# A change to a kernel

A Trainium2 kernel in raw Bass. Each change is traced through the code before it is run; then its result is given, and at the end why.

## The inputs

From the reference program:

~~~python
kernel_name = 'mk_vit_tower_d1_tok_img512_r4_b161ea'
~~~

The reference program's inputs, by name, type and shape:

~~~text
x: float32 [16, 3, 112, 112]
L0_tok_W_patch: float32 [768, 128]
L0_tok_b_patch: float32 [128]
L0_tok_pos_embed: float32 [1, 49, 128]
L0_tok_W_coord: float32 [128, 8]
L0_tok_b_coord: float32 [8]
L0_tok_W_spinor: float32 [128, 4]
L0_tok_b_spinor: float32 [4]
L0_tok_W_embed: float32 [8, 128]
L0_tok_b_embed: float32 [128]
L0_tok_ln_gamma: float32 [128]
L0_tok_ln_beta: float32 [128]
L0_tok_W_out: float32 [128, 128]
L0_tok_b_out: float32 [128]
L0_attn_Wq: float32 [128, 128]
L0_attn_bq: float32 [128]
L0_attn_Wk: float32 [128, 128]
L0_attn_bk: float32 [128]
L0_attn_Wv: float32 [128, 128]
L0_attn_bv: float32 [128]
L0_attn_gn_w: float32 [128]
L0_attn_gn_b: float32 [128]
L0_attn_gamma: float32 []
L0_ffn_Wr: float32 [128, 64]
L0_ffn_sWg: float32 [2, 128, 128]
L0_ffn_sWu: float32 [2, 128, 128]
L0_ffn_sWd: float32 [2, 128, 128]
L0_ffn_Wg: float32 [64, 128, 128]
L0_ffn_Wu: float32 [64, 128, 128]
L0_ffn_Wd: float32 [64, 128, 128]
~~~

## The kernel

This version passes the check below. Parts that the changes do not touch are left out, as marked.

~~~python
from contextlib import ExitStack
import numpy as np
import concourse.bass as bass
from concourse import mybir
ALU = mybir.AluOpType
ACT = mybir.ActivationFunctionType
AX = mybir.AxisListType
F32 = mybir.dt.float32
F32R = mybir.dt.float32r
BATCH, CHANNELS, IMG, PATCH = 16, 3, 112, 16
GRID = IMG // PATCH
SEQ = GRID * GRID
TOKENS = BATCH * SEQ
DIM = 128
PDIM = CHANNELS * PATCH * PATCH
KCHUNKS = PDIM // 128
COORD, SPINOR = 8, 4
CS = COORD + SPINOR
HEADS = 8
HD = DIM // HEADS
TILE_ROWS = 64
TILE_HEADS = TILE_ROWS // HD
EXPERTS, SHARED, TOPK = 64, 2, 6
ALL_EXPERTS = EXPERTS + SHARED
EPS = 1e-5
PAIR = 2 * SEQ
PAIRS = TOKENS // PAIR
HALF = TOKENS // 2
QUAD = PAIRS // 2
BITS = 6
SENT = 8
WCOLS = 3 * DIM
STEP = 3
ROUNDS = ALL_EXPERTS // STEP
UNITS = 2 * STEP
RING = 3
ATTN_BUFS = 3
LAG = 3
WLOADS = 6
def layout_constants():
    c128 = np.zeros((128, 256 + TILE_HEADS + 1 + 128), np.float32)
    c128[:, 0:128] = np.eye(128)
    c128[:, 128:256] = np.eye(128) - 1.0 / 128
    c128[:, 256:256 + TILE_HEADS] = np.arange(128)[:, None] // HD % TILE_HEADS == np.arange(TILE_HEADS)[None, :]
    c128[:, 256 + TILE_HEADS] = 1.0 / 128
    c128[0, 257 + TILE_HEADS:] = 1.0
    tok = np.arange(PAIR)
    same = tok[:, None] // SEQ == tok[None, :] // SEQ
    diff = tok[None, :] - tok[:, None]
    keep = same & (diff >= 0)
    cpair = np.zeros((PAIR, PAIR + 2 * BITS * PAIR), np.float32)
    cpair[:, 0:PAIR] = same
    for b in range(BITS):
        bit = (np.maximum(diff, 0) >> b) & 1
        mask = keep if b == 0 else np.ones_like(keep)
        cpair[:, PAIR * (1 + b):PAIR * (2 + b)] = bit * mask
        cpair[:, PAIR * (1 + BITS + b):PAIR * (2 + BITS + b)] = (1 - bit) * mask
    return c128, cpair
def build(nc, patches, w_patch, pos, cols, bias_cs, rows, small_w, embed_w, gamma, c128_d, cpair_d,
          experts_w, out):
    with ExitStack() as ctx:
        def sb(name, shape, dt=F32):
            return ctx.enter_context(nc.sbuf_tensor(name, shape, dt))
        def sem(name):
            return ctx.enter_context(nc.semaphore(name))
        gates_dram = nc.dram_tensor("gates_dram", [ALL_EXPERTS, TOKENS], F32, kind="Internal").ap()
        raw_w = sb("raw_w", [128, ALL_EXPERTS, WCOLS])
        c128 = sb("c128", [128, 256 + TILE_HEADS + 1 + 128])
        cpair = sb("cpair", [PAIR, PAIR * (1 + 2 * BITS)])
        colv = sb("colv", [128, 6])
        csb = sb("csb", [CS, 1])
# ... lines 72 to 76 left out
        warm = sb("warm", [1, 8])
        ident = c128[:, 0:128]
        center = c128[:, 128:256]
        head_mask = c128[:, 256:256 + TILE_HEADS]
        mean_col = c128[:, 256 + TILE_HEADS:257 + TILE_HEADS]
        first_row = c128[0:EXPERTS, 257 + TILE_HEADS:]
        same_image = cpair[:, 0:PAIR]
        b_patch, b_embed, ln_gamma, ln_beta, bq, bk = (colv[:, i:i + 1] for i in range(6))
# ... lines 85 to 88 left out
        big = sb("big", [128, (TILE_HEADS + ATTN_BUFS) * TOKENS])
        assert KCHUNKS * TOKENS + PDIM <= (TILE_HEADS + ATTN_BUFS) * TOKENS
        pat = big[:, 0:KCHUNKS * TOKENS].rearrange("p (j k t) -> p j k t", j=2, k=KCHUNKS)
        wpat = big[:, KCHUNKS * TOKENS:KCHUNKS * TOKENS + PDIM].rearrange("p (k n) -> p k n", k=KCHUNKS)
# ... lines 93 to 98 left out
        tC = sb("tC", [128, TOKENS])
# ... lines 100 to 133 left out
        ps = ctx.enter_context(nc.psum_tensor("ps", [128, 8, 512], F32))
        def wide(j, b, m=128):
            return ps[0:m, 4 * j + b, 0:HALF]
        def tall(c, b, n=DIM):
            return ps[0:PAIR, 4 * (c // QUAD) + b, (c % QUAD) * n:(c % QUAD + 1) * n]
        def talls(j, b, n=DIM):
            return ps[0:PAIR, 4 * j + b, 0:QUAD * n].rearrange("p (c n) -> p c n", n=n)
        def turned(c, bank, m=128):
            return ps[0:m, bank, (c % QUAD) * PAIR:(c % QUAD + 1) * PAIR]
        def qs(j):
            return slice(j * QUAD, (j + 1) * QUAD)
        def hs(j):
            return slice(j * HALF, (j + 1) * HALF)
        def pr(c):
            return slice(c * PAIR, (c + 1) * PAIR)
        in_w = sem("in_w")
        in_patch = [[sem(f"in_patch{j}{p}") for p in range(KCHUNKS // 2)] for j in range(2)]
        in_small = sem("in_small")
        in_const = sem("in_const")
        in_experts = [sem(f"in_experts{g}") for g in range(WLOADS)]
        gates_stored = sem("gates_stored")
        gate_in = [sem(f"gate_in{u}") for u in range(UNITS)]
        out_stored = sem("out_stored")
        p_embed = sem("p_embed")
        p_cs = sem("p_cs")
        p_man = sem("p_man")
        p_center = sem("p_center")
        p_bias = sem("p_bias")
        p_h = sem("p_h")
        p_turn1 = sem("p_turn1")
        p_q = sem("p_q")
        p_k = sem("p_k")
        p_v = sem("p_v")
# ... lines 167 to 175 left out
        a_warm = sem("a_warm")
        a_cs = sem("a_cs")
        a_man = sem("a_man")
        a_bq = sem("a_bq")
        a_sq = sem("a_sq")
        a_turn1 = sem("a_turn1")
        a_q = sem("a_q")
        a_k = sem("a_k")
        a_gmean = sem("a_gmean")
        a_gsq = sem("a_gsq")
        a_xhi = sem("a_xhi")
        a_y2T = sem("a_y2T")
        a_exp = sem("a_exp")
        a_gate_bc = sem("a_gate_bc")
        g_prep = sem("g_prep")
        g_pow = [sem(f"g_pow{i}") for i in range(3)]
        a_gsd = sem("a_gsd")
        g_res = sem("g_res")
        g_ones = sem("g_ones")
        g_sumres = sem("g_sumres")
        g_half = sem("g_half")
        v_prep = sem("v_prep")
        v_x = sem("v_x")
        v_cs = sem("v_cs")
        v_q = sem("v_q")
        v_h = sem("v_h")
        v_norm2 = sem("v_norm2")
        g_wt = sem("g_wt")
        v_enh = sem("v_enh")
        v_xc = sem("v_xc")
        v_bias = sem("v_bias")
        v_var = [sem(f"v_var{i}") for i in range(3)]
        v_norm = sem("v_norm")
        v_v = sem("v_v")
        v_mask = sem("v_mask")
        v_gsum = sem("v_gsum")
# ... lines 212 to 237 left out
        gu_cols, dn_cols = slice(0, 2 * DIM), slice(2 * DIM, WCOLS)
        def raw(e, cols):
            if isinstance(e, int):
                return raw_w[:, e, cols]
            return raw_w[:, bass.ds(e, 1), cols].rearrange("p o n -> p (o n)")
        block = ctx.enter_context(nc.Block())
        def at_least(eng, s, value):
            if isinstance(value, int) and value <= 0:
                return
            eng.wait_ge(s, value)
        @block.sync
        def _(sp):
            sp.dma_start(wpat, w_patch).then_inc(in_w, 16)
            for j in range(2):
                for p in range(KCHUNKS // 2):
                    sp.dma_start(pat[:, j, 2 * p:2 * p + 2, :], patches[:, j, 2 * p:2 * p + 2, :]).then_inc(in_patch[j][p], 16)
                if j == 0:
                    sp.dma_start(colv[:], cols).then_inc(in_small, 16)
                    sp.dma_start(posT[:], pos).then_inc(in_small, 16)
                    sp.dma_start(csb[:], bias_cs).then_inc(in_small, 16)
                    sp.dma_start(smallw[:], small_w).then_inc(in_small, 16)
                    sp.dma_start(embw[:], embed_w).then_inc(in_small, 16)
            sp.dma_start(c128[:], c128_d).then_inc(in_const, 16)
            sp.dma_start(rowv[:], rows.broadcast_to([PAIR, 4, DIM])).then_inc(in_const, 16)
            sp.dma_start(gam[:, 0:1], gamma.broadcast_to([PAIR, 1])).then_inc(in_const, 16)
            sp.dma_start(cpair[:], cpair_d).then_inc(in_const, 16)
            n = ALL_EXPERTS // WLOADS
            for g in range(WLOADS):
                sp.dma_start(raw_w[:, g * n:(g + 1) * n, :], experts_w[:, g * n:(g + 1) * n, :]).then_inc(in_experts[g], 16)
            def load_gate(e, u):
                sp.dma_start(gate_bc[:, u % STEP, hs(u // STEP)], gates_dram[bass.ds(e, 1), hs(u // STEP)].broadcast_to(
                    [128, HALF])).then_inc(gate_in[u], 16)
            def next_gate(t, u):
                sp.wait_ge(gated_ready, UNITS * t - UNITS + u + 1)
                load_gate(STEP * t + u % STEP, u)
            for j in range(2):
                sp.wait_ge(v_gateT, j + 1)
                sp.dma_start(gates_dram[SHARED:, hs(j)], gateT[:, hs(j)]).then_inc(gates_stored, 16)
                sp.wait_ge(gates_stored, 16 * (j + 1))
                if j == 0:
                    for u in range(SHARED):
                        next_gate(1, u)
            for u in range(SHARED, UNITS):
                next_gate(1, u)
            with sp.Fori(2, ROUNDS) as t:
                for u in range(UNITS):
                    next_gate(t, u)
            for j in range(2):
                sp.wait_ge(fin_ready, j + 1)
                sp.dma_start(out[:, hs(j)], tC[:, hs(j)]).then_inc(out_stored, 16)
            sp.wait_ge(out_stored, 32)
        @block.gpsimd
        def _(pool):
            steps = [0]
            def link(ins):
                steps[0] += 1
                ins.then_inc(pool_chain, 1)
                pool.wait_ge(pool_chain, steps[0])
# ... lines 296 to 304 left out
            def inverse_root(stage, j):
                pool.wait_ge(v_var[stage], j + 1)
                nc.gpsimd.tensor_tensor(rstd[:, stage, qs(j)], var_eps[:, stage, qs(j)], half_neg[:],
                                        ALU.pow).then_inc(g_pow[stage], 1)
            gh = HEADS * QUAD
            def shifted_residual(j):
                pool.wait_ge(v_norm, j + 1)
                nc.gpsimd.tensor_tensor(h_tok[:, qs(j), :], h_tok[:, qs(j), :],
                                        gn_b.unsqueeze(1).broadcast_to([PAIR, QUAD, DIM]), ALU.add).then_inc(g_res, 1)
            def group_gain(j):
                pool.wait_ge(v_cen, j + 1)
                nc.gpsimd.tensor_tensor(weighted[:, qs(j), :], n_tok[:, qs(j), :],
                                        gn_w.unsqueeze(1).broadcast_to([PAIR, QUAD, DIM]), ALU.mult).then_inc(g_wt, 1)
            def residual_sum(j):
                pool.wait_ge(v_norm2, j + 1)
                nc.gpsimd.tensor_tensor(h_tok[:, qs(j), :], h_tok[:, qs(j), :], n_tok[:, qs(j), :],
                                        ALU.add).then_inc(g_sumres, 1)
# ... lines 322 to 327 left out
            def gated_unit(t, u, first=False):
                n, k, e = UNITS * t + u, u % RING, u % STEP
                if not first:
                    pool.wait_ge(gate_in[u], 16 * t)
                elif e >= SHARED:
                    pool.wait_ge(a_gate_bc, u // STEP + 1)
                pool.wait_ge(silu_ready, n + 1)
                at_least(pool, hid_ready, n - RING + 1)
                nc.gpsimd.tensor_tensor(gated[:, k, :], silu[:, k, :], gate_bc[:, e, hs(u // STEP)],
                                        ALU.mult).then_inc(gated_ready, 1)
# ... lines 338 to 352 left out
        def _(act):
            def copy(out_ap, in_ap, s):
                nc.scalar.activation(out_ap, in_ap, ACT.Copy).then_inc(s, 1)
            act.wait_ge(in_small, 80)
            brought = [0]
            def bring_table(function):
                i = brought[0]
                brought[0] += 1
                nc.scalar.activation(warm[:, i:i + 1], csb[0:1, :], function).then_inc(a_warm, 1)
            bring_table(ACT.Square)
            def spinor_square(j):
                act.wait_ge(p_cs, j + 1)
                nc.scalar.activation(cs_sq[:, hs(j)], wide(j, 1, CS), ACT.Square, bias=csb[:, 0:1]).then_inc(a_cs, 1)
            def manifold(j):
                act.wait_ge(p_man, 2 * j + 1)
                nc.scalar.activation(tB[:, hs(j)], wide(j, 2), ACT.Identity, bias=b_embed).then_inc(a_man, 1)
            def centred_square(j):
                act.wait_ge(p_center, j + 1)
                act.wait_ge(v_enh, j + 1)
                nc.scalar.activation(tB[:, hs(j)], wide(j, 0), ACT.Square).then_inc(a_sq, 1)
            def masked_query(j):
                act.wait_ge(p_q, j + 1)
                for h in range(TILE_HEADS // 2):
                    ins = nc.scalar.activation(q_one[:, h, hs(j)], wide(j, 0), ACT.Identity, bias=bq_mask[:, h:h + 1],
                                               scale=head_mask[:, h:h + 1])
                ins.then_inc(a_q, 1)
            def keys(j):
                act.wait_ge(p_k, j + 1)
                nc.scalar.activation(tB[:, hs(j)], wide(j, 1), ACT.Identity, bias=bk).then_inc(a_k, 1)
            def turned_input(j):
                act.wait_ge(p_turn1, j + 1)
                copy(tA[:, hs(j)], wide(j, 3), a_turn1)
            spinor_square(0)
# ... lines 386 to 389 left out
            centred_square(1)
            act.wait_ge(in_const, 64)
            nc.scalar.activation(bq_mask[:], head_mask, ACT.Copy, scale=bq).then_inc(a_bq, 1)
            act.wait_ge(a_bq, 1)
            for j in range(2):
                turned_input(j)
# ... lines 396 to 399 left out
            def group_mean(j):
                act.wait_ge(p_gmean, j + 1)
                nc.scalar.activation(g_mean[:, j * gh:(j + 1) * gh], ps[0:PAIR, 4 * j, 0:gh], ACT.Copy,
                                     scale=1.0 / (SEQ * HD)).then_inc(a_gmean, 1)
            def group_square(j):
                act.wait_ge(v_cen, j + 1)
                nc.scalar.activation(v_tok[:, qs(j), :], n_tok[:, qs(j), :], ACT.Square).then_inc(a_gsq, 1)
            def group_root(j):
                act.wait_ge(v_gvar, j + 1)
                nc.scalar.activation(g_mean[:, j * gh:(j + 1) * gh], g_sum[:, j * gh:(j + 1) * gh],
                                     ACT.Sqrt).then_inc(a_gsd, 1)
            def normalised(j):
                act.wait_ge(p_turn2, j + 1)
                copy(tB[:, hs(j)], wide(j, 3), a_y2T)
                copy(x_hi[:, hs(j)], wide(j, 3), a_xhi)
            def router_exp(j):
                act.wait_ge(v_logit, j + 1)
                nc.scalar.activation(prob[:, qs(j), 0:EXPERTS], gate[:, qs(j), :], ACT.Exp).then_inc(a_exp, 1)
            def gate_up_hi(t, e):
                at_least(act, up_ready, UNITS * t - UNITS + STEP + e + 1)
                nc.scalar.activation(w_hi[:, e, gu_cols], raw(STEP * t + e, gu_cols), ACT.Copy).then_inc(gu_hi_ready, 1)
            def down_hi(t, e):
                at_least(act, down_done, UNITS * t - UNITS + STEP + e + 1)
                nc.scalar.activation(w_hi[:, e, dn_cols], raw(STEP * t + e, dn_cols), ACT.Copy).then_inc(dn_hi_ready, 1)
            def unit_silu(n, k):
                act.wait_ge(gate_ready, n + 1)
                at_least(act, gated_ready, n - RING + 1)
                nc.scalar.activation(silu[:, k, :], ps[:, 2 * k, 0:HALF], ACT.Silu).then_inc(silu_ready, 1)
            def hidden_hi(n, k):
                act.wait_ge(hid_ready, n + 1)
                at_least(act, down_done, n - RING + 1)
                nc.scalar.activation(hid_hi[:, k, :], ps[:, 2 * k + 1, 0:HALF], ACT.Copy).then_inc(hid_hi_ready, 1)
            def gates_spread(j):
                act.wait_ge(p_spread, j + 1)
                copy(gate_bc[:, SHARED, hs(j)], wide(1, 3), a_gate_bc)
            act.wait_ge(in_experts[0], 16)
            for e in range(STEP):
                gate_up_hi(0, e)
# ... lines 438 to 458 left out
            for g in range(1, WLOADS):
                act.wait_ge(in_experts[g], 16)
            def rounds(t, units, last=False):
                for u in units:
                    n = UNITS * t + u
                    unit_silu(n, u % RING)
                    hidden_hi(n - 1, (u - 1) % RING)
                    if u < STEP:
                        down_hi(t, u)
                    elif not last:
                        gate_up_hi(t + 1, u - STEP)
            unit_silu(5, 2)
            hidden_hi(2, 2)
            gate_up_hi(1, 0)
            gates_spread(1)
            hidden_hi(3, 0)
            gate_up_hi(1, 1)
            hidden_hi(4, 1)
            gate_up_hi(1, 2)
            with act.Fori(1, ROUNDS - 1) as t:
                rounds(t, range(UNITS))
            rounds(ROUNDS - 1, range(UNITS), True)
            hidden_hi(UNITS * ROUNDS - 1, RING - 1)
        @block.vector
        def _(dve):
            steps = [0]
            def link(ins):
                steps[0] += 1
                ins.then_inc(dve_chain, 1)
                dve.wait_ge(dve_chain, steps[0])
            dve.wait_ge(in_small, 80)
            nc.vector.tensor_scalar(w_og[:], w_out, ln_gamma, None, ALU.mult).then_inc(v_prep, 1)
            nc.vector.tensor_copy(beta_bc[:], ln_beta.broadcast_to([128, PAIR])).then_inc(v_prep, 1)
            def embed(j):
                dve.wait_ge(p_embed, j + 1)
                nc.vector.scalar_tensor_tensor(
                    out=tA[:, hs(j)].rearrange("p (b s) -> p b s", s=SEQ),
                    in0=wide(j, 0).rearrange("p (b s) -> p b s", s=SEQ), scalar=b_patch,
                    in1=posT[:].unsqueeze(1).broadcast_to([128, BATCH // 2, SEQ]),
                    op0=ALU.add, op1=ALU.add).then_inc(v_x, 1)
            def coordinates(j):
                dve.wait_ge(a_cs, j + 1)
                nc.vector.tensor_scalar(cs_val[:, hs(j)], wide(j, 1, CS), csb[:, 0:1], None, ALU.add).then_inc(v_cs, 1)
            def enhance(j):
                dve.wait_ge(a_man, j + 1)
                dve.wait_ge(p_man, 2 * j + 2)
                link(nc.vector.tensor_tensor(tC[:, hs(j)], wide(j, 3), tB[:, hs(j)], ALU.mult))
                nc.vector.tensor_tensor(tC[:, hs(j)], tC[:, hs(j)], tA[:, hs(j)], ALU.add).then_inc(v_enh, 1)
            def centred(j):
                dve.wait_ge(a_sq, j + 1)
                nc.vector.tensor_copy(tA[:, hs(j)], wide(j, 0)).then_inc(v_xc, 1)
            def output_bias():
                dve.wait_ge(in_const, 64)
                dve.wait_ge(p_bias, 1)
                nc.vector.tensor_tensor(out_bias[:], ps[0:PAIR, 3, 0:DIM], b_out, ALU.add).then_inc(v_bias, 1)
            def enhanced_variance(j):
                dve.wait_ge(p_h, j + 1)
                nc.vector.tensor_scalar(var_eps[:, 0, qs(j)], ps[0:PAIR, 4 * j + 2, 0:QUAD], EPS, None,
                                        ALU.add).then_inc(v_var[0], 1)
            def hidden_state(j):
                dve.wait_ge(v_bias, 1)
                dve.wait_ge(g_pow[0], j + 1)
                for c in range(j * QUAD, (j + 1) * QUAD):
                    last = nc.vector.scalar_tensor_tensor(out=h_tok[:, c, :], in0=tall(c, 1), scalar=rstd[:, 0, c:c + 1],
                                                          in1=out_bias[:], op0=ALU.mult, op1=ALU.add)
                last.then_inc(v_h, 1)
            def row_stats(stage, j):
                for c in range(j * QUAD, (j + 1) * QUAD):
                    last = nc.vector.bn_stats(stat[:, c, :], h_tok[:, c, :])
                link(last)
                for c in range(j * QUAD, (j + 1) * QUAD):
                    last = nc.vector.bn_aggr(mv[:, c, :], stat[:, c, :])
                link(last)
                nc.vector.tensor_scalar(var_eps[:, stage, qs(j)], mv[:, qs(j), 1], EPS, None, ALU.add).then_inc(v_var[stage], 1)
            def first_stats(j):
                dve.wait_ge(v_h, j + 1)
                row_stats(1, j)
            def row_norm(stage, j, s):
                dve.wait_ge(g_pow[stage], j + 1)
                for c in range(j * QUAD, (j + 1) * QUAD):
                    last = nc.vector.tensor_scalar(n_tok[:, c, :], h_tok[:, c, :], mv[:, c, 0:1],
                                                   rstd[:, stage, c:c + 1], ALU.subtract, ALU.mult)
                last.then_inc(s, 1)
            def decay_matrix(bits):
                dve.wait_ge(g_gam, 1)
                for b in bits:
                    bit = cpair[:, PAIR * (1 + b):PAIR * (2 + b)]
                    nbit = cpair[:, PAIR * (1 + BITS + b):PAIR * (2 + BITS + b)]
                    link(nc.vector.scalar_tensor_tensor(out=decay[:] if b == 0 else dfac[:], in0=bit,
                                                        scalar=gam[:, b:b + 1], in1=nbit, op0=ALU.mult, op1=ALU.add))
                    if b:
                        link(nc.vector.tensor_tensor(decay[:], decay[:], dfac[:], ALU.mult))
            def masked_queries(j):
                dve.wait_ge(a_q, j + 1)
                for h in range(TILE_HEADS // 2, TILE_HEADS):
                    ins = nc.vector.tensor_scalar(q_one[:, h, hs(j)], wide(j, 0), head_mask[:, h:h + 1],
                                                  bq_mask[:, h:h + 1], ALU.mult, ALU.add)
                ins.then_inc(v_q, 1)
            def values(j):
                dve.wait_ge(p_v, j + 1)
                nc.vector.tensor_tensor(v_tok[:, qs(j), :], talls(j, 2), bv.unsqueeze(1).broadcast_to([PAIR, QUAD, DIM]),
                                        ALU.add).then_inc(v_v, 1)
            def decayed(c):
                for g in range(2):
                    dve.wait_ge(p_score, 2 * c + g + 1)
                    if c >= ATTN_BUFS:
                        dve.wait_ge(p_attn, c - ATTN_BUFS + 1)
                    w = HEADS // 2
                    nc.vector.tensor_tensor(
                        attn[:, c % ATTN_BUFS, g * HALF:(g + 1) * HALF].rearrange("p (h q) -> p h q", h=w),
                        ps[0:PAIR, score_bank(c, g), 0:HALF].rearrange("p (h q) -> p h q", h=w),
                        decay[:].unsqueeze(1).broadcast_to([PAIR, w, PAIR]), ALU.mult).then_inc(v_mask, 1)
            gh = HEADS * QUAD
            def by_head(ap):
                return ap.rearrange("p c (h d) -> p (c h) d", d=HD)
            def over_head(t, j):
                return t[:, j * gh:(j + 1) * gh].unsqueeze(2).broadcast_to([PAIR, gh, HD])
            def group_sum(j):
                dve.wait_ge(p_attn, QUAD * (j + 1))
                nc.vector.tensor_reduce(g_sum[:, j * gh:(j + 1) * gh], by_head(talls(j, 1)), AX.X,
                                        ALU.add).then_inc(v_gsum, 1)
            def group_center(j):
                dve.wait_ge(a_gmean, j + 1)
                nc.vector.tensor_tensor(by_head(n_tok[:, qs(j), :]), by_head(talls(j, 1)), over_head(g_mean, j),
                                        ALU.subtract).then_inc(v_cen, 1)
            def group_squares(j):
                dve.wait_ge(a_gsq, j + 1)
                nc.vector.tensor_reduce(g_sum[:, j * gh:(j + 1) * gh], by_head(v_tok[:, qs(j), :]),
                                        AX.X, ALU.add).then_inc(v_gsum, 1)
            def group_var(j):
                dve.wait_ge(p_gvar, j + 1)
                nc.vector.tensor_scalar(g_sum[:, j * gh:(j + 1) * gh], ps[0:PAIR, 4 * j + 2, 0:gh], 1.0 / (SEQ * HD), EPS,
                                        ALU.mult, ALU.add).then_inc(v_gvar, 1)
            def group_root(j):
                v, m, r = (t[:, j * gh:(j + 1) * gh] for t in (g_sum, g_mean, g_rstd))
                dve.wait_ge(a_gsd, j + 1)
                link(nc.vector.reciprocal(r, m))
                link(nc.vector.tensor_tensor(m, r, r, ALU.mult))
                link(nc.vector.scalar_tensor_tensor(out=m, in0=m, scalar=-0.5, in1=v, op0=ALU.mult, op1=ALU.mult))
                link(nc.vector.scalar_tensor_tensor(out=r, in0=m, scalar=1.5, in1=r, op0=ALU.add, op1=ALU.mult))
            def group_apply(j):
                dve.wait_ge(g_wt, j + 1)
                dve.wait_ge(g_res, j + 1)
                link(nc.vector.tensor_tensor(by_head(weighted[:, qs(j), :]), by_head(weighted[:, qs(j), :]),
                                             over_head(g_rstd, j), ALU.mult))
                nc.vector.tensor_tensor(h_tok[:, qs(j), :], h_tok[:, qs(j), :], weighted[:, qs(j), :],
                                        ALU.add).then_inc(v_h2, 1)
                dve.wait_ge(v_h2, j + 1)
                row_stats(2, j)
            def input_lo(j):
                dve.wait_ge(a_xhi, j + 1)
                nc.vector.tensor_tensor(x_lo[:, hs(j)], wide(j, 3), x_hi[:, hs(j)].bitcast(F32),
                                        ALU.subtract).then_inc(v_xlo, 1)
            over_experts = [PAIR, QUAD, EXPERTS]
            def over(i, j):
                return r_stat[:, i, qs(j)].unsqueeze(2).broadcast_to(over_experts)
            def router_max(j):
                dve.wait_ge(p_logit, j + 1)
                link(nc.vector.tensor_reduce(r_stat[:, 0, qs(j)], talls(j, 2, EXPERTS), AX.X, ALU.max))
                nc.vector.tensor_tensor(gate[:, qs(j), :], talls(j, 2, EXPERTS), over(0, j), ALU.subtract).then_inc(v_logit, 1)
            def router_top(j):
                probs = prob[:, qs(j), 0:EXPERTS]
                dve.wait_ge(a_exp, j + 1)
                link(nc.vector.tensor_reduce(r_stat[:, 1, qs(j)], probs, AX.X, ALU.add))
                link(nc.vector.reciprocal(r_stat[:, 2, qs(j)], r_stat[:, 1, qs(j)]))
                dve.wait_ge(g_prep, 1)
                nc.vector.tensor_tensor(probs, probs, over(2, j), ALU.mult).then_inc(v_prob, 1)
            def router_pick(j):
                dve.wait_ge(v_prob, j + 1)
                for c in range(j * QUAD, (j + 1) * QUAD):
                    last = nc.vector.max(top8[:, c, :], prob[:, c, :])
                link(last)
                link(nc.vector.memset(top8[:, qs(j), TOPK:], -1.0))
                for c in range(j * QUAD, (j + 1) * QUAD):
                    last = nc.vector.match_replace(repl[:, c, :], top8[:, c, :], prob[:, c, :], -2.0)
                last.then_inc(v_pick, 1)
            def router_gates(j):
                probs = prob[:, qs(j), 0:EXPERTS]
                dve.wait_ge(v_pick, j + 1)
                link(nc.vector.tensor_reduce(r_stat[:, 0, qs(j)], top8[:, qs(j), 0:TOPK], AX.X, ALU.add))
                link(nc.vector.reciprocal(r_stat[:, 3, qs(j)], r_stat[:, 0, qs(j)]))
                link(nc.vector.scalar_tensor_tensor(out=gate[:, qs(j), :], in0=repl[:, qs(j), 0:EXPERTS], scalar=-1.5,
                                                    in1=probs, op0=ALU.is_lt, op1=ALU.mult))
                nc.vector.tensor_tensor(gate[:, qs(j), :], gate[:, qs(j), :], over(3, j), ALU.mult).then_inc(v_gate, 1)
            def gates_turned(j):
                dve.wait_ge(p_gateT, j + 1)
                nc.vector.tensor_copy(gateT[:, hs(j)], ps[0:EXPERTS, 7, 0:HALF]).then_inc(v_gateT, 1)
            def gate_up_lo(t, e):
                dve.wait_ge(gu_hi_ready, STEP * t + e + 1)
                at_least(dve, up_ready, UNITS * t - UNITS + STEP + e + 1)
                nc.vector.tensor_tensor(w_lo[:, e, gu_cols], raw(STEP * t + e, gu_cols), w_hi[:, e, gu_cols].bitcast(F32),
                                        ALU.subtract).then_inc(gu_lo_ready, 1)
            def down_lo(t, e):
                dve.wait_ge(dn_hi_ready, STEP * t + e + 1)
                at_least(dve, down_done, UNITS * t - UNITS + STEP + e + 1)
                nc.vector.tensor_tensor(w_lo[:, e, dn_cols], raw(STEP * t + e, dn_cols), w_hi[:, e, dn_cols].bitcast(F32),
                                        ALU.subtract).then_inc(dn_lo_ready, 1)
            def hidden(n, k):
                dve.wait_ge(gated_ready, n + 1)
                dve.wait_ge(up_ready, n + 1)
                up = ps[:, 2 * k + 1, 0:HALF]
                nc.vector.tensor_tensor(up, up, gated[:, k, :], ALU.mult).then_inc(hid_ready, 1)
            def hidden_lo(n, k):
                dve.wait_ge(hid_hi_ready, n + 1)
                at_least(dve, down_done, n - RING + 1)
                nc.vector.tensor_tensor(hid_lo[:, k, :], ps[:, 2 * k + 1, 0:HALF], hid_hi[:, k, :].bitcast(F32),
                                        ALU.subtract).then_inc(hid_lo_ready, 1)
            embed(0)
            coordinates(0)
            decay_matrix(range(0, 3))
            enhance(0)
            embed(1)
            centred(0)
            coordinates(1)
            output_bias()
            enhanced_variance(0)
            decay_matrix(range(3, 5))
            enhance(1)
            hidden_state(0)
            centred(1)
            first_stats(0)
            decay_matrix(range(5, BITS))
            enhanced_variance(1)
            row_norm(1, 0, v_norm)
            hidden_state(1)
            first_stats(1)
            masked_queries(0)
            values(0)
            row_norm(1, 1, v_norm)
            decayed(0)
            masked_queries(1)
            values(1)
            decayed(1)
            decayed(2)
            for e in range(STEP):
                decayed(QUAD - 1 + e)
                if e == 1:
                    group_sum(0)
                gate_up_lo(0, e)
                down_lo(0, e)
            group_center(0)
# ... lines 700 to 705 left out
            group_sum(1)
            row_norm(2, 0, v_norm2)
            group_center(1)
            input_lo(0)
# ... lines 710 to 714 left out
            router_top(0)
            row_norm(2, 1, v_norm2)
            hidden(0, 0)
            hidden(1, 1)
# ... lines 719 to 730 left out
            hidden_lo(2, 2)
            def rounds(t, units, last=False):
                for u in units:
                    n = UNITS * t + u
                    first = isinstance(t, int) and t == 0
                    hidden(n, u % RING)
                    if not (first and u == STEP):
                        hidden_lo(n - 1, (u - 1) % RING)
                    if u < STEP:
                        down_lo(t, u)
                    elif not last:
                        gate_up_lo(t + 1, u - STEP)
            rounds(0, range(STEP, UNITS))
            with dve.Fori(1, ROUNDS - 1) as t:
                rounds(t, range(UNITS))
            rounds(ROUNDS - 1, range(UNITS), True)
            hidden_lo(UNITS * ROUNDS - 1, RING - 1)
            dve.wait_ge(p_sum, 1)
            for j in range(2):
                if j == 1:
                    dve.wait_ge(down_done, UNITS * ROUNDS)
                nc.vector.tensor_copy(tC[:, hs(j)], ps[:, 6 + j, 0:HALF]).then_inc(fin_ready, 1)
        @block.tensor
        def _(pe):
            mm = nc.tensor.matmul
            def keep_clock(bank, n):
                for _ in range(n):
                    mm(ps[:, bank, 0:256], ident, c128[:, 0:256], start=True, stop=True)
            def embed(j, k):
                if k % 2 == 0:
                    pe.wait_ge(in_patch[j][k // 2], 16)
                ins = mm(wide(j, 0), wpat[:, k, :], pat[:, j, k, :], start=(k == 0), stop=(k == KCHUNKS - 1))
                if k == KCHUNKS - 1:
                    ins.then_inc(p_embed, 1)
            def coordinates(j):
                pe.wait_ge(v_x, j + 1)
                mm(wide(j, 1, CS), w_cs, tA[:, hs(j)], start=True, stop=True).then_inc(p_cs, 1)
            def manifold(j):
                pe.wait_ge(v_cs, j + 1)
                mm(wide(j, 2), embw[:, 0:DIM], cs_val[:, hs(j)], start=True, stop=True).then_inc(p_man, 1)
                mm(wide(j, 3), embw[:, DIM:], cs_sq[:, hs(j)], start=True, stop=True).then_inc(p_man, 1)
            def centre(j):
                pe.wait_ge(v_enh, j + 1)
                mm(wide(j, 0), center, tC[:, hs(j)], start=True, stop=True).then_inc(p_center, 1)
            def hidden_state(j):
                pe.wait_ge(v_xc, j + 1)
                for c in range(j * QUAD, (j + 1) * QUAD):
                    mm(tall(c, 1), tA[:, pr(c)], w_og[:], start=True, stop=True)
                    ins = mm(ps[0:PAIR, 4 * j + 2, c % QUAD:c % QUAD + 1], tB[:, pr(c)], mean_col, start=True, stop=True)
                ins.then_inc(p_h, 1)
            pe.wait_ge(in_w, 16)
            for k in range(KCHUNKS):
                embed(0, k)
            pe.wait_ge(in_small, 80)
            embed(1, 0)
            embed(1, 1)
            coordinates(0)
            embed(1, 2)
            embed(1, 3)
            manifold(0)
            embed(1, 4)
            embed(1, 5)
            pe.wait_ge(in_const, 64)
            centre(0)
            pe.wait_ge(v_prep, 2)
            mm(ps[0:PAIR, 3, 0:DIM], beta_bc[:], w_out, start=True, stop=True).then_inc(p_bias, 1)
            coordinates(1)
            hidden_state(0)
            manifold(1)
            pe.wait_ge(v_bias, 1)
            keep_clock(3, F1)
            centre(1)
            keep_clock(3, F2)
            hidden_state(1)
            keep_clock(3, F3)
            def turn(j, bank, src, s, m=128):
                for c in range(j * QUAD, (j + 1) * QUAD):
                    ins = nc.tensor.transpose(turned(c, bank, m), src[:, c, :], ident[0:PAIR, 0:PAIR])
                ins.then_inc(s, 1)
            def attention_inputs(j):
                pe.wait_ge(v_norm, j + 1)
                turn(j, 4 * j + 3, n_tok, p_turn1)
                keep_clock(4 * j + 2, F4)
                pe.wait_ge(a_turn1, j + 1)
                mm(wide(j, 0), w_q, tA[:, hs(j)], start=True, stop=True).then_inc(p_q, 1)
                mm(wide(j, 1), w_k, tA[:, hs(j)], start=True, stop=True).then_inc(p_k, 1)
                for c in range(j * QUAD, (j + 1) * QUAD):
                    ins = mm(tall(c, 2), tA[:, pr(c)], w_v, start=True, stop=True)
                ins.then_inc(p_v, 1)
            def scores(c):
                j = c // QUAD
                if c % QUAD == 0:
                    pe.wait_ge(v_v, j + 1)
                    pe.wait_ge(v_q, j + 1)
                    pe.wait_ge(a_k, j + 1)
                for g in range(2):
                    i = 2 * (c % QUAD) + g
                    if i >= 3:
                        pe.wait_ge(v_mask, 2 * QUAD * j + i - 2)
                    if c >= 1:
                        keep_clock(score_bank(c, g), F5[g] if c < 6 else 1)
                    tile = slice(g * TILE_ROWS, (g + 1) * TILE_ROWS)
                    mm(ps[0:PAIR, score_bank(c, g), 0:HALF], tB[tile, pr(c)], q_one[tile, :, pr(c)], start=True,
                       stop=True).then_inc(p_score, 1)
            def attend(c):
                pe.wait_ge(v_mask, 2 * c + 2)
                if c >= PAIRS - 2:
                    keep_clock(6, F6)
                for h in range(HEADS):
                    ins = mm(tall(c, 1)[:, h * HD:(h + 1) * HD], attn[:, c % ATTN_BUFS, h * PAIR:(h + 1) * PAIR],
                             v_tok[:, c, h * HD:(h + 1) * HD], start=True, stop=True)
                ins.then_inc(p_attn, 1)
            def group_total(n, j, b, s):
                gh = HEADS * QUAD
                pe.wait_ge(v_gsum, n)
                mm(ps[0:PAIR, 4 * j + b, 0:gh], same_image, g_sum[:, j * gh:(j + 1) * gh], start=True, stop=True).then_inc(s, 1)
            def turn_normalised(j):
                pe.wait_ge(v_norm2, j + 1)
                turn(j, 4 * j + 3, n_tok, p_turn2)
            def logits(j):
                pe.wait_ge(a_y2T, j + 1)
                for c in range(j * QUAD, (j + 1) * QUAD):
                    ins = mm(tall(c, 2, EXPERTS), tB[:, pr(c)], w_router, start=True, stop=True)
                ins.then_inc(p_logit, 1)
            def residual(j, stop):
                pe.wait_ge(g_sumres, j + 1)
                for c in range(j * QUAD, (j + 1) * QUAD):
                    ins = mm(turned(c, 6 + j), h_tok[:, c, :], ident[0:PAIR, 0:PAIR], start=False, stop=stop,
                             skip_group_check=True)
                return ins
            def gates(j):
                pe.wait_ge(v_gate, j + 1)
                turn(j, 7, gate, p_gateT, EXPERTS)
            def spread_gates(j):
                pe.wait_ge(v_gateT, j + 1)
                mm(wide(1, 3), first_row, gateT[:, hs(j)], start=True, stop=True).then_inc(p_spread, 1)
            attention_inputs(0)
            scores(0)
# ... lines 869 to 885 left out
            def split_product(dst, hi, lo, x_hi_ap, x_lo_ap, start, stop):
                mm(dst, hi, x_hi_ap, start=start, stop=False, skip_group_check=True)
                mm(dst, hi, x_lo_ap, start=False, stop=False, skip_group_check=True)
                return mm(dst, lo, x_hi_ap, start=False, stop=stop, skip_group_check=True)
            def down(t, u, first=False, last=False):
                n = UNITS * t + u
                pe.wait_ge(hid_hi_ready, n + 1)
                pe.wait_ge(hid_lo_ready, n + 1)
                e = u % STEP
                if u < STEP:
                    pe.wait_ge(dn_hi_ready, STEP * t + e + 1)
                    pe.wait_ge(dn_lo_ready, STEP * t + e + 1)
                split_product(ps[:, 6 + u // STEP, 0:HALF], w_hi[:, e, 2 * DIM:], w_lo[:, e, 2 * DIM:], hid_hi[:, u % RING, :],
                              hid_lo[:, u % RING, :], first, last).then_inc(down_done, 1)
            def gate_product(t, u):
                n, k, e, j = UNITS * t + u, u % RING, u % STEP, u // STEP
                if u < STEP:
                    pe.wait_ge(gu_hi_ready, STEP * t + e + 1)
                    pe.wait_ge(gu_lo_ready, STEP * t + e + 1)
                at_least(pe, silu_ready, n - RING + 1)
                split_product(ps[:, 2 * k, 0:HALF], w_hi[:, e, 0:DIM], w_lo[:, e, 0:DIM], x_hi[:, hs(j)], x_lo[:, hs(j)],
                              True, True).then_inc(gate_ready, 1)
            def up_product(t, u):
                n, k, e, j = UNITS * t + u, u % RING, u % STEP, u // STEP
                at_least(pe, hid_lo_ready, n - RING + 1)
                split_product(ps[:, 2 * k + 1, 0:HALF], w_hi[:, e, DIM:2 * DIM], w_lo[:, e, DIM:2 * DIM], x_hi[:, hs(j)],
                              x_lo[:, hs(j)], True, True).then_inc(up_ready, 1)
            pe.wait_ge(a_xhi, 1)
            pe.wait_ge(v_xlo, 1)
            gate_product(0, 0)
            up_product(0, 0)
            pe.wait_ge(v_logit, 1)
            for u in (1, 2):
                gate_product(0, u)
                up_product(0, u)
            keep_clock(7, F7)
            turn_normalised(1)
            keep_clock(6, F8)
            logits(1)
            pe.wait_ge(a_xhi, 2)
            pe.wait_ge(v_xlo, 2)
            for u in range(STEP, UNITS):
                gate_product(0, u)
            gates(0)
            up_product(0, 3)
            pe.wait_ge(v_logit, 2)
            down(0, 0, True)
            up_product(0, 4)
            down(0, 1)
            spread_gates(0)
            pe.wait_ge(a_gate_bc, 1)
            keep_clock(7, F9)
            gates(1)
            spread_gates(1)
            down(0, 2)
            up_product(0, 5)
            gate_product(1, 0)
            pe.wait_ge(a_gate_bc, 2)
            down(0, 3, True)
            up_product(1, 0)
            for u in range(1, UNITS):
                gate_product(1, u)
                down(*((0, UNITS + u - LAG) if u < LAG else (1, u - LAG)))
                up_product(1, u)
            with pe.Fori(2, ROUNDS) as t:
                for u in range(UNITS):
                    gate_product(t, u)
                    down(*((t - 1, UNITS + u - LAG) if u < LAG else (t, u - LAG)))
                    up_product(t, u)
            t = ROUNDS - 1
            residual(0, True).then_inc(p_sum, 1)
            down(t, 3)
            residual(1, False)
            down(t, 4)
            down(t, 5, last=True)
F5 = (1, 0)
F6 = 1
F7, F8, F9 = 6, 2, 4
F1, F2, F3, F4 = 3, 2, 2, 2
def score_bank(c, g):
    return 4 * (c // QUAD) + (3, 0, 2)[(2 * (c % QUAD) + g) % 3]
def kernel(**inputs):
    import concourse.bacc as bacc
    from concourse.bass_utils import run_bass_kernel_spmd
    a = {k.replace("L0_", ""): np.asarray(v) for k, v in inputs.items()}
    c128, cpair = layout_constants()
    x = a["x"].reshape(BATCH, CHANNELS, GRID, PATCH, GRID, PATCH).transpose(1, 3, 5, 0, 2, 4)
    embed = np.zeros((CS, 2 * DIM), np.float32)
    embed[0:COORD, 0:DIM] = a["tok_W_embed"]
    embed[COORD:, DIM:] = 1.0
    gates_up = [np.concatenate([a["ffn_sWg"], a["ffn_Wg"]]), np.concatenate([a["ffn_sWu"], a["ffn_Wu"]]),
                np.concatenate([a["ffn_sWd"], a["ffn_Wd"]])]
    arrays = {
        "patches": x.reshape(KCHUNKS, 128, 2, HALF).transpose(1, 2, 0, 3),
        "w_patch": a["tok_W_patch"].reshape(KCHUNKS, 128, DIM).transpose(1, 0, 2),
        "pos": a["tok_pos_embed"][0].T,
        "cols": np.stack([a["tok_b_patch"], a["tok_b_embed"], a["tok_ln_gamma"], a["tok_ln_beta"], a["attn_bq"],
# ... lines 983 to 988 left out
        "gamma": a["attn_gamma"].reshape(1, 1),
        "c128": c128,
        "cpair": cpair,
        "experts_w": np.concatenate(gates_up, axis=2).transpose(1, 0, 2),
# ... lines 993 to 995 left out
    for name, value in arrays.items():
        value = np.ascontiguousarray(value)
        feed[f"in_{name}"] = value
        args.append(nc.dram_tensor(f"in_{name}", value.shape, mybir.dt.from_np(value.dtype), kind="ExternalInput").ap())
    args.append(nc.dram_tensor("out_t", (DIM, TOKENS), F32, kind="ExternalOutput").ap())
# ... lines 1001 to 1004 left out
~~~

## The check

Each version is built for the chip and then run in the instruction-level simulator with its race detector on. The run must end, and the outputs must be finite and agree with the reference within bounds. A version can fail by a data race, a semaphore race, a deadlock, NaN or inf, wrong values, a read of memory that it has not written, or a refusal by the build. The simulator fills memory that was never written with NaN and refuses most reads of bytes that still belong to an earlier tile. The race detector takes semaphore waits and drains, with what follows from them, as order. Queue order serves between TensorE's matmuls and transposes, except in the row-tile case below; on another engine it does not order a compute instruction's write after an earlier compute instruction's read, whatever the distance. It also counts as data races, when nothing orders them, two engines on one PSUM bank and 32-partition quadrant, reads included; two matmuls from different row tiles of one tiling mode into one bank and quadrant; and two Pool instructions in which different Q7 cores both read or both write the same 16 partitions, the cores being counted from each operand's start partition. A wait on an engine's compute instruction covers its earlier compute instructions. Most reads of SBUF or PSUM bytes last written under another tensor's name are refused, padding included.

## Change 1, to the kernel above

~~~diff
--- before.py
+++ after.py
@@ -56,6 +56,7 @@
         cpair[:, PAIR * (1 + b):PAIR * (2 + b)] = bit * mask
         cpair[:, PAIR * (1 + BITS + b):PAIR * (2 + BITS + b)] = (1 - bit) * mask
     return c128, cpair
+assert ROUNDS % 2 == 0
 def build(nc, patches, w_patch, pos, cols, bias_cs, rows, small_w, embed_w, gamma, c128_d, cpair_d,
           experts_w, out):
     with ExitStack() as ctx:
@@ -146,7 +147,7 @@
             return slice(j * HALF, (j + 1) * HALF)
         def pr(c):
             return slice(c * PAIR, (c + 1) * PAIR)
-        in_w = sem("in_w")
+        in_w = [sem(f"in_w{p}") for p in range(KCHUNKS // 2)]
         in_patch = [[sem(f"in_patch{j}{p}") for p in range(KCHUNKS // 2)] for j in range(2)]
         in_small = sem("in_small")
         in_const = sem("in_const")
@@ -194,6 +195,7 @@
         g_ones = sem("g_ones")
         g_sumres = sem("g_sumres")
         g_half = sem("g_half")
+        v_ones = sem("v_ones")
         v_prep = sem("v_prep")
         v_x = sem("v_x")
         v_cs = sem("v_cs")
@@ -247,9 +249,10 @@
             eng.wait_ge(s, value)
         @block.sync
         def _(sp):
-            sp.dma_start(wpat, w_patch).then_inc(in_w, 16)
             for j in range(2):
                 for p in range(KCHUNKS // 2):
+                    if j == 0:
+                        sp.dma_start(wpat[:, 2 * p:2 * p + 2, :], w_patch[:, 2 * p:2 * p + 2, :]).then_inc(in_w[p], 16)
                     sp.dma_start(pat[:, j, 2 * p:2 * p + 2, :], patches[:, j, 2 * p:2 * p + 2, :]).then_inc(in_patch[j][p], 16)
                 if j == 0:
                     sp.dma_start(colv[:], cols).then_inc(in_small, 16)
@@ -475,8 +478,9 @@
             gate_up_hi(1, 1)
             hidden_hi(4, 1)
             gate_up_hi(1, 2)
-            with act.Fori(1, ROUNDS - 1) as t:
-                rounds(t, range(UNITS))
+            with act.Fori(0, ROUNDS // 2 - 1) as i:
+                rounds(2 * i + 1, range(UNITS))
+                rounds(2 * i + 2, range(UNITS))
             rounds(ROUNDS - 1, range(UNITS), True)
             hidden_hi(UNITS * ROUNDS - 1, RING - 1)
         @block.vector
@@ -486,6 +490,7 @@
                 steps[0] += 1
                 ins.then_inc(dve_chain, 1)
                 dve.wait_ge(dve_chain, steps[0])
+            nc.vector.memset(tC[:, 0:256], 1.0).then_inc(v_ones, 1)
             dve.wait_ge(in_small, 80)
             nc.vector.tensor_scalar(w_og[:], w_out, ln_gamma, None, ALU.mult).then_inc(v_prep, 1)
             nc.vector.tensor_copy(beta_bc[:], ln_beta.broadcast_to([128, PAIR])).then_inc(v_prep, 1)
@@ -497,7 +502,7 @@
                     in1=posT[:].unsqueeze(1).broadcast_to([128, BATCH // 2, SEQ]),
                     op0=ALU.add, op1=ALU.add).then_inc(v_x, 1)
             def coordinates(j):
-                dve.wait_ge(a_cs, j + 1)
+                dve.wait_ge(p_cs, j + 1)
                 nc.vector.tensor_scalar(cs_val[:, hs(j)], wide(j, 1, CS), csb[:, 0:1], None, ALU.add).then_inc(v_cs, 1)
             def enhance(j):
                 dve.wait_ge(a_man, j + 1)
@@ -505,7 +510,7 @@
                 link(nc.vector.tensor_tensor(tC[:, hs(j)], wide(j, 3), tB[:, hs(j)], ALU.mult))
                 nc.vector.tensor_tensor(tC[:, hs(j)], tC[:, hs(j)], tA[:, hs(j)], ALU.add).then_inc(v_enh, 1)
             def centred(j):
-                dve.wait_ge(a_sq, j + 1)
+                dve.wait_ge(p_center, j + 1)
                 nc.vector.tensor_copy(tA[:, hs(j)], wide(j, 0)).then_inc(v_xc, 1)
             def output_bias():
                 dve.wait_ge(in_const, 64)
@@ -549,7 +554,8 @@
                     if b:
                         link(nc.vector.tensor_tensor(decay[:], decay[:], dfac[:], ALU.mult))
             def masked_queries(j):
-                dve.wait_ge(a_q, j + 1)
+                dve.wait_ge(p_q, j + 1)
+                dve.wait_ge(a_bq, 1)
                 for h in range(TILE_HEADS // 2, TILE_HEADS):
                     ins = nc.vector.tensor_scalar(q_one[:, h, hs(j)], wide(j, 0), head_mask[:, h:h + 1],
                                                   bq_mask[:, h:h + 1], ALU.mult, ALU.add)
@@ -665,16 +671,17 @@
                                         ALU.subtract).then_inc(hid_lo_ready, 1)
             embed(0)
             coordinates(0)
-            decay_matrix(range(0, 3))
             enhance(0)
             embed(1)
             centred(0)
+            decay_matrix(range(0, 2))
             coordinates(1)
             output_bias()
             enhanced_variance(0)
-            decay_matrix(range(3, 5))
+            decay_matrix(range(2, 4))
             enhance(1)
             hidden_state(0)
+            decay_matrix(range(4, 5))
             centred(1)
             first_stats(0)
             decay_matrix(range(5, BITS))
@@ -683,8 +690,8 @@
             hidden_state(1)
             first_stats(1)
             masked_queries(0)
+            row_norm(1, 1, v_norm)
             values(0)
-            row_norm(1, 1, v_norm)
             decayed(0)
             masked_queries(1)
             values(1)
@@ -741,8 +748,9 @@
                     elif not last:
                         gate_up_lo(t + 1, u - STEP)
             rounds(0, range(STEP, UNITS))
-            with dve.Fori(1, ROUNDS - 1) as t:
-                rounds(t, range(UNITS))
+            with dve.Fori(0, ROUNDS // 2 - 1) as i:
+                rounds(2 * i + 1, range(UNITS))
+                rounds(2 * i + 2, range(UNITS))
             rounds(ROUNDS - 1, range(UNITS), True)
             hidden_lo(UNITS * ROUNDS - 1, RING - 1)
             dve.wait_ge(p_sum, 1)
@@ -753,9 +761,9 @@
         @block.tensor
         def _(pe):
             mm = nc.tensor.matmul
-            def keep_clock(bank, n):
+            def keep_clock(bank, n, width=256):
                 for _ in range(n):
-                    mm(ps[:, bank, 0:256], ident, c128[:, 0:256], start=True, stop=True)
+                    mm(ps[:, bank, 0:width], ident, c128[:, 0:width], start=True, stop=True)
             def embed(j, k):
                 if k % 2 == 0:
                     pe.wait_ge(in_patch[j][k // 2], 16)
@@ -767,6 +775,7 @@
                 mm(wide(j, 1, CS), w_cs, tA[:, hs(j)], start=True, stop=True).then_inc(p_cs, 1)
             def manifold(j):
                 pe.wait_ge(v_cs, j + 1)
+                pe.wait_ge(a_cs, j + 1)
                 mm(wide(j, 2), embw[:, 0:DIM], cs_val[:, hs(j)], start=True, stop=True).then_inc(p_man, 1)
                 mm(wide(j, 3), embw[:, DIM:], cs_sq[:, hs(j)], start=True, stop=True).then_inc(p_man, 1)
             def centre(j):
@@ -774,12 +783,17 @@
                 mm(wide(j, 0), center, tC[:, hs(j)], start=True, stop=True).then_inc(p_center, 1)
             def hidden_state(j):
                 pe.wait_ge(v_xc, j + 1)
+                pe.wait_ge(a_sq, j + 1)
                 for c in range(j * QUAD, (j + 1) * QUAD):
                     mm(tall(c, 1), tA[:, pr(c)], w_og[:], start=True, stop=True)
                     ins = mm(ps[0:PAIR, 4 * j + 2, c % QUAD:c % QUAD + 1], tB[:, pr(c)], mean_col, start=True, stop=True)
                 ins.then_inc(p_h, 1)
-            pe.wait_ge(in_w, 16)
+            pe.wait_ge(v_ones, 1)
+            for _ in range(F0):
+                mm(ps[:, 0, 0:256], tC[:, 0:128], tC[:, 0:256], start=True, stop=True)
             for k in range(KCHUNKS):
+                if k % 2 == 0:
+                    pe.wait_ge(in_w[k // 2], 16)
                 embed(0, k)
             pe.wait_ge(in_small, 80)
             embed(1, 0)
@@ -820,11 +834,13 @@
             def scores(c):
                 j = c // QUAD
                 if c % QUAD == 0:
-                    pe.wait_ge(v_v, j + 1)
                     pe.wait_ge(v_q, j + 1)
+                    pe.wait_ge(a_q, j + 1)
                     pe.wait_ge(a_k, j + 1)
                 for g in range(2):
                     i = 2 * (c % QUAD) + g
+                    if i == 2:
+                        pe.wait_ge(v_v, j + 1)
                     if i >= 3:
                         pe.wait_ge(v_mask, 2 * QUAD * j + i - 2)
                     if c >= 1:
@@ -834,6 +850,7 @@
                        stop=True).then_inc(p_score, 1)
             def attend(c):
                 pe.wait_ge(v_mask, 2 * c + 2)
+                pe.wait_ge(v_v, c // QUAD + 1)
                 if c >= PAIRS - 2:
                     keep_clock(6, F6)
                 for h in range(HEADS):
@@ -943,15 +960,15 @@
             pe.wait_ge(a_gate_bc, 2)
             down(0, 3, True)
             up_product(1, 0)
-            for u in range(1, UNITS):
-                gate_product(1, u)
-                down(*((0, UNITS + u - LAG) if u < LAG else (1, u - LAG)))
-                up_product(1, u)
-            with pe.Fori(2, ROUNDS) as t:
-                for u in range(UNITS):
+            def rounds(t, units):
+                for u in units:
                     gate_product(t, u)
                     down(*((t - 1, UNITS + u - LAG) if u < LAG else (t, u - LAG)))
                     up_product(t, u)
+            rounds(1, range(1, UNITS))
+            with pe.Fori(1, ROUNDS // 2) as i:
+                rounds(2 * i, range(UNITS))
+                rounds(2 * i + 1, range(UNITS))
             t = ROUNDS - 1
             residual(0, True).then_inc(p_sum, 1)
             down(t, 3)
@@ -960,6 +977,7 @@
             down(t, 5, last=True)
 F5 = (1, 0)
 F6 = 1
+F0 = 4
 F7, F8, F9 = 6, 2, 4
 F1, F2, F3, F4 = 3, 2, 2, 2
 def score_bank(c, g):
~~~

### Trace

1. Diff inventory.
 - Module: `assert ROUNDS % 2 == 0`.
 - `in_w` becomes a list of three semaphores; the `w_patch` load is cut into three DMAs, interleaved with the j=0 patch loads; PE waits `in_w[k // 2]` at even k.
 - New `v_ones`: DVE memsets `tC[:, 0:256]`; PE runs F0=4 matmuls from tC into bank 0.
 - ACT, DVE and PE dynamic loops are unrolled by two.
 - DVE `coordinates` waits `p_cs` instead of `a_cs`; PE `manifold` gains `a_cs`.
 - DVE `centred` waits `p_center` instead of `a_sq`; PE `hidden_state` gains `a_sq`.
 - DVE `masked_queries` waits `p_q` and `a_bq` instead of `a_q`; PE `scores` gains `a_q`, and its `v_v` wait moves to i == 2; `attend` gains `v_v`.
 - DVE order: `decay_matrix` pieces are cut differently; `row_norm(1, 1, v_norm)` goes before `values(0)`.
 - `keep_clock` gains `width=256`.

2. Constants. SEQ = 49, TOKENS = 784, PAIR = 98, PAIRS = 8, QUAD = 4, HALF = 392, KCHUNKS = 768/128 = 6, ALL_EXPERTS = 66, ROUNDS = 22. The assertion 22 % 2 == 0 holds.

3. `in_w`. Three DMAs cover chunks 0:2, 2:4 and 4:6, each on its own semaphore to 16. PE at k=0, 2, 4 waits `in_w[0..2]`, so wpat[:, k, :] has landed before `embed(0, k)`. `embed(1, k)` comes later on PE, so all three waits have passed. No semaphore is shared by two flights. Closed.

4. Warm matmuls. Is tC written before the read, and may DVE overwrite it later? `nc.vector.memset(tC[:, 0:256], 1.0).then_inc(v_ones, 1)` writes 256 columns; PE waits `v_ones` at 1 and reads 0:128 and 0:256, all inside. The first later write of tC is `enhance(0)`, behind `p_man` at 2, whose increment is on a PE matmul issued after the four; the wait covers earlier PE instructions, and through PE's `v_ones` wait the memset too. Output is bank 0, 256 fp32, one bank; `embed(0, 0)` restarts it with start=True on the same engine. No other engine uses bank 0 then. Closed.

5. Loops. ACT and DVE: `Fori(0, 10)` gives i=0: t=1, 2; i=5: t=11, 12; i=9: t=19, 20; then t=21 is written out. Previously `Fori(1, 21)` gave 1..20: the same. PE: `rounds(1, range(1, UNITS))` does u=1..5 with `down(0, 4)`, `down(0, 5)`, `down(1, 0)`, and so on, as the removed loop did. `Fori(1, 11)` gives t=2, 3 up to 20, 21, matching `Fori(2, 22)`. SP keeps 2..21. Semaphore targets stay functions of t, so values agree: at t=21, u=5, n=131. Sums times constants were already formed, as in `gate_up_hi(t + 1, ...)`. Closed.

6. `coordinates`: what now orders DVE and ACT on the spinor bank? ACT's `spinor_square(j)`: `act.wait_ge(p_cs, j + 1)`, then an activation reading `wide(j, 1, CS)`, which is `ps[0:12, 4*j + 1, 0:392]`. DVE's `coordinates(j)`: now `dve.wait_ge(p_cs, j + 1)`, then a `tensor_scalar` reading the same `wide(j, 1, CS)`. For j=0 both are released by the single `p_cs` increment to 1 and both read bank 1, partitions 0–11, quadrant 0. Formerly `a_cs` put DVE's read after ACT's completion.
 Is there another path? The new `a_cs` wait stands on PE in `manifold`, which follows DVE's read through `v_cs`; it orders nothing between the two readers. Before `coordinates(0)`, DVE has waited `v_ones` (its own), `in_small` and `p_embed`; none comes from ACT's square. In the other direction, `spinor_square(0)` waits only `in_small` and `p_cs`, and its earlier ACT work is the table warm-up. So the two reads are unordered in both directions. The Trainium skill's PSUM page says that ScalarE and VectorE on one bank and quadrant at once raise a collision, two reads included, and the check counts that as a data race. The finding stands.

7. `centred`. ACT `centred_square(j)` waits `p_center` and `v_enh`, then reads `wide(j, 0)`; DVE `centred(j)` waits `p_center` and copies `wide(j, 0)`. For j=0 that is bank 0, all four quadrants. PE's new `a_sq` wait in `hidden_state` protects tB and the later rewrite of the bank, not reader against reader. Second instance of the same fault.

8. `masked_queries`. ACT `masked_query(j)` does two activations from `wide(j, 0)` after `p_q`; DVE now does two `tensor_scalar` ops from the same bank after `p_q` and `a_bq`. `a_bq` covers `bq_mask`, and comes before the query reads. The q_one heads 0–1 and 2–3 are disjoint, so SBUF is clean, but bank 4j is read by both. Third instance.

9. `scores` and `attend`. Banks in order of i: 3, 0, 2. Bank 0 is rewritten at i=1 after `v_q` and `a_q`, so both query readers are done. Bank 2 is rewritten at i=2, after `v_v`; `attend` waits `v_v` before v_tok is read. No bytes are exposed there.

10. DVE reorder. `row_norm(1, 1)` waits `g_pow[1]` at 2, which follows `first_stats(1)`, already issued. `values(0)` only moves later, and `scores` no longer needs it until i=2. The decay bits still run 0–5 in order: 0–1, 2–3, 4, 5. `decay_matrix(range(0, 2))` keeps its `g_gam` wait; the Pool instruction that raises it is left out. No cycle appears: `manifold`'s `a_cs` needs `p_cs` and ACT's earlier work, `hidden_state`'s `a_sq` needs `p_center`, `v_enh` and ACT's earlier work, and none of that waits for PE work behind the PE wait in question.

11. Weighing. The loops, warm matmuls and split loads close. Three pairs of ACT and DVE reads on a shared PSUM bank and quadrant lost their ordering wait. The first met is `spinor_square(0)` against `coordinates(0)` on bank 1, both released by one increment, so the clash is expected on every schedule. The values would otherwise be right, and nothing hangs. The forecast is a data race in the form of a PSUM bank conflict.

Verdict before the run: it fails with a data race (chance of passing: 4 in 100).

### Result

The version failed with a data race.

~~~text
PsumBankConflict: PSUM bank conflict (core 0): Activation READ(ps) and the earlier DVE READ(ps) both use PSUM bank 1, partitions 0-31, and nothing orders them: the earlier instruction is DVE instruction #5 and engine Activation is only synchronized with DVE instructions through #4.
Prior Instruction I-686 : DVE TensorScalarPtr wait:S[p_cs]>=1 out=[dt.float32@narrow_set:[[1568, 12], [1, 392]]] in=[dt.float32@ps_set+512:[[4096, 12], [1, 392]], dt.float32@csb_set:[[1, 12], [1, 1]]] op0=AluOpType.add reverse0=False op1=AluOpType.bypass reverse1=False apply_transpose=False is_tensor_scalar_addr=False is_scalar_tensor_tensor=False is_tensor_tensor_scan=False negate_second_output=False  update:S[v_cs]++1
Current Instruction I-274 : ACT Activation wait:S[p_cs]>=1 out=[dt.float32@narrow_set+784:[[1568, 12], [1, 392]]] in=[dt.float32@ps_set+512:[[4096, 12], [1, 392]], dt.float32@csb_set:[[1, 12], [1, 1]], 1, 0] func=ActivationFunctionType.Square  update:S[a_cs]++1
~~~

## Trying a fix

Step 6 found this fault: DVE #5, I-686, is `coordinates(0)`, and I-274 is `spinor_square(0)`. Activation knows DVE only through #4, `embed(0)`. Each reader pair needs one reader waiting for the other. Steps 7 and 8 name the same slip in `centred` and `masked_queries`.

~~~diff
--- before.py
+++ after.py
@@ -503,5 +503,5 @@
                     op0=ALU.add, op1=ALU.add).then_inc(v_x, 1)
             def coordinates(j):
-                dve.wait_ge(p_cs, j + 1)
+                dve.wait_ge(a_cs, j + 1)
                 nc.vector.tensor_scalar(cs_val[:, hs(j)], wide(j, 1, CS), csb[:, 0:1], None, ALU.add).then_inc(v_cs, 1)
             def enhance(j):
@@ -511,5 +511,5 @@
                 nc.vector.tensor_tensor(tC[:, hs(j)], tC[:, hs(j)], tA[:, hs(j)], ALU.add).then_inc(v_enh, 1)
             def centred(j):
-                dve.wait_ge(p_center, j + 1)
+                dve.wait_ge(a_sq, j + 1)
                 nc.vector.tensor_copy(tA[:, hs(j)], wide(j, 0)).then_inc(v_xc, 1)
             def output_bias():
@@ -555,5 +555,5 @@
                         link(nc.vector.tensor_tensor(decay[:], decay[:], dfac[:], ALU.mult))
             def masked_queries(j):
-                dve.wait_ge(p_q, j + 1)
+                dve.wait_ge(a_q, j + 1)
                 dve.wait_ge(a_bq, 1)
                 for h in range(TILE_HEADS // 2, TILE_HEADS):
~~~

Each DVE reader now waits for the ACT reader, which itself waited for the matmul, so all three bank pairs are ordered for both halves. The ACT work needs nothing from the waiting DVE instruction, so no cycle is expected. The PE waits added on `a_cs`, `a_sq` and `a_q` are then redundant and stay. The decay reorder, moved `v_v` wait, warm matmuls and unrolled loops remain untested beyond this early stop, and left-out lines could hide another fault; the printed code shows none. Chance of passing: 91 in 100.

The patched version passed the check.

The run confirms that the three restored DVE waits are enough for the check; the patched version was not run on a chip. The patch cures the fault in all three pairs, though no run tested the `a_sq` or `a_q` hunk alone. It gives up the overlap of the ACT and DVE reads that the change sought. The PE waits added on `a_cs`, `a_sq` and `a_q`, and DVE's `a_bq` wait, stay as redundant lines. The PE wait added on `v_ones` is still needed. The rest of the change stands.

## Why change 1 failed

The rule that decides the case is in the check and in the Trainium skill's PSUM page: two engines on one bank and quadrant at once collide, reads against reads included. Before the change, DVE's waits on `a_cs`, `a_sq` and `a_q` put its read after ACT's completion in each pair.

A chip would be harmed when the reads overlap: the page gives error 1004 and mostly wrong data for colliding readers.

The trace in hindsight. Step 6 decided it, and the run of change 1 settles that pair. Steps 7 and 8 name the `centred` and `masked_queries` pairs. These are sound by the same rule, but no run showed either alone, since the check stopped at the first; the patched version waits for `a_sq` and `a_q` again. The `g_gam` increment in step 10 rested on left-out lines, and the trace said so. One detail of step 6 is false: DVE does not wait `v_ones`; its memset raises that semaphore and PE waits on it. The finding does not rest on it.

To carry over. When a wait on another engine's read of a PSUM bank is replaced by a wait on the matmul that filled it, check whether both engines then read one bank and quadrant unordered. A wait added on the later PE consumer does not order the two readers.
